# A change to a kernel

A Trainium2 kernel in raw Bass. Each change is traced through the code before it is run; then its result is given, and at the end why.

## The inputs

From the reference program:

~~~python
kernel_name = 'mk_early_fusion_d2_tok_img1024_r4_b6b0b3'
~~~

The reference program's inputs, by name, type and shape:

~~~text
x: float32 [32, 3, 96, 96]
txt: float32 [32, 32, 256]
L0_tok_ln1_g: float32 [768]
L0_tok_ln1_b: float32 [768]
L0_tok_W_proj: float32 [768, 256]
L0_tok_b_proj: float32 [256]
L0_tok_ln2_g: float32 [256]
L0_tok_ln2_b: float32 [256]
L0_tok_cls_token: float32 [1, 1, 256]
L0_tok_pos_emb: float32 [1, 37, 256]
L0_attn_w_qkv: float32 [256, 768]
L0_attn_w_proj: float32 [256, 256]
L0_attn_b_proj: float32 [256]
L0_ffn_Wr: float32 [256, 8]
L0_ffn_W1: float32 [8, 256, 1024]
L0_ffn_W2: float32 [8, 1024, 256]
L1_attn_weight: float32 [4096, 256]
L1_ffn_clip_x: float32 [1]
L1_ffn_clip_down: float32 [1]
L1_ffn_w_gate: float32 [704, 256]
L1_ffn_w_up: float32 [704, 256]
L1_ffn_w_down: float32 [256, 704]
~~~

## The kernel

This version passes the check below. Parts that the changes do not touch are left out, as marked.

~~~python
from contextlib import ExitStack
import concourse.bass as bass
from concourse import mybir
F32 = mybir.dt.float32
F32R = mybir.dt.float32r
BF16 = mybir.dt.bfloat16
I32 = mybir.dt.int32
U32 = mybir.dt.uint32
ALU = mybir.AluOpType
ACT = mybir.ActivationFunctionType
X = mybir.AxisListType.X
EPS = 1e-5
NB = 32
NPT = 36
NT = 69
D = 256
NH = 16
HD = D // NH
HP = 32
PAIRS = NB // 2
SIDE = 6
# ... lines 22 to 26 left out
CH = NH // 4
HALF = 8 * NT
CW = 4 * NT
W2T = 2 * NT
# ... lines 31 to 39 left out
def tokens(nc, k, ins):
    with ExitStack() as ctx:
        sb = lambda n, s, d=F32: ctx.enter_context(nc.sbuf_tensor(n, s, d))
        used = []
        sem = lambda n: used.append(ctx.enter_context(nc.semaphore(n))) or used[-1]
# ... lines 45 to 93 left out
        def _(sp):
            for hh in range(SIDE):
                g, q = hh // 4, hh % 4
                src = ins["x"][:, :, PIX * hh:PIX * hh + PIX, :].rearrange("b c r w -> b c (r w)")
                dst = img[g][32 * q:32 * q + 32].rearrange("b (c r) w -> b c (r w)", c=3)
                sp.dma_start(dst, src).then_inc(s_img[g], 16)
# ... lines 100 to 107 left out
            sp.dma_start(k.H[NPT:NPT + 1, :, :], cls[0:1, :].unsqueeze(1).broadcast_to([1, NB, D])).then_inc(s_cls, 16)
# ... lines 109 to 111 left out
        def _(act):
# ... lines 113 to 118 left out
            act.dma_start(g2[:], row("L0_tok_ln2_g").broadcast_to([NPT, D])).then_inc(s_row, 16)
            act.dma_start(b2[:], row("L0_tok_ln2_b").broadcast_to([NPT, D])).then_inc(s_row, 16)
# ... lines 121 to 124 left out
            for w in range(3):
                for c in range(0, 6, 2):
# ... lines 127 to 130 left out
                    act.activation(xt[w % 2][:, c, :], bk[c % 2][:, 0:384], ACT.Identity,
                                   bias=b1[:, c % 2, c // 2:c // 2 + 1],
                                   scale=g1[:, c % 2, c // 2:c // 2 + 1]).then_inc(s_te[0], 1)
                for e in range(2):
                    act.wait_ge(s_z, 2 * w + e + 1)
                    src = bk[2 + e][:, 0:384].rearrange("p (w h b) -> p w h b", w=2, h=SIDE)
                    for v in range(2):
                        dst = zt[:, e].rearrange("p b (h w) -> p w h b", w=SIDE)[:, 2 * w + v]
                        i = act.activation(dst, src[:, v], ACT.Identity, bias=bp[:, e:e + 1])
                    i.then_inc(s_ze, 1)
            for q in range(NB // 4):
# ... lines 142 to 144 left out
                for j in range(4):
                    b = 4 * q + j
                    i = act.activation(zn[q % 2][:, j, :], bk[2 * (q % 4) + j // 2][0:NPT, D * (j % 2):D * (j % 2) + D],
                                       ACT.Identity, bias=nmr[:, b:b + 1], scale=rs2[:, b:b + 1])
                i.then_inc(s_zn, 1)
        @block.gpsimd
        def _(pool):
# ... lines 152 to 158 left out
            def positions(q):
                pool.wait_ge(s_zg, q + 1)
                pool.tensor_tensor(k.H[0:NPT, 4 * q:4 * q + 4, :], zn[q % 2][:],
                                   pos[:].unsqueeze(1).broadcast_to([NPT, 4, D]), ALU.add).then_inc(s_pos, 1)
# ... lines 163 to 173 left out
        def _(dve):
# ... lines 175 to 188 left out
            for w in range(SIDE):
                for g in range(2):
                    v = img[g][:, :, PIX * w:PIX * w + PIX]
                    o = xn[g][:, w, :].rearrange("p (r x) -> p r x", x=PIX)
                    i = dve.tensor_scalar(o, v, mv[g][:, w, 0:1], rs[g][:, w:w + 1], ALU.subtract, ALU.mult)
# ... lines 194 to 213 left out
            def gain(q):
                dve.wait_ge(s_zn, q + 1)
                z = zn[q % 2][:]
                dve.tensor_tensor(z, z, g2[:].unsqueeze(1).broadcast_to([NPT, 4, D]), ALU.mult).then_inc(s_zg, 1)
# ... lines 218 to 235 left out
                        pe.wait_ge(s_te[c % 2], (n - 2) // 2 + 1)
                    for v in range(2):
                        for g in range(2):
                            src = xn[g][:, 2 * w + v, 128 * c:128 * c + 128]
                            i = pe.transpose(bk[c % 2][:, 192 * v + 128 * g:192 * v + 128 * g + size[g]], src,
                                             k.ident[0:size[g], 0:size[g]])
                    i.then_inc(s_tp, 1)
                pe.wait_ge(s_te[0], 3 * w + 3)
                pe.wait_ge(s_te[1], 3 * w + 3)
                for e in range(2):
                    if w >= 1:
                        pe.wait_ge(s_ze, 2 * (w - 1) + e + 1)
                    for c in range(6):
                        i = pe.matmul(bk[2 + e][:, 0:384], wt[:, c % 2, c // 2, 128 * e:128 * e + 128],
                                      xt[w % 2][:, c, :], start=(c == 0), stop=(c == 5))
                    i.then_inc(s_z, 1)
            pe.wait_ge(s_ze, 6)
            for q in range(NB // 4):
                if q >= 4:
                    pe.wait_ge(s_zn, q - 3)
                for j in range(4):
                    for e in range(2):
                        o = D * (j % 2) + 128 * e
                        i = pe.transpose(bk[2 * (q % 4) + j // 2][0:NPT, o:o + 128], zt[:, e, 4 * q + j, :],
                                         k.ident[:])
                i.then_inc(s_zt, 1)
    clear(nc, used)
def attention_tables(nc, k, ctx):
    sb = lambda n, s, d=F32: ctx.enter_context(nc.sbuf_tensor(n, s, d))
    k.wqk = sb("at_wqk", [128, 2, 2, D])
    k.wv = sb("at_wv", [128, 2, D])
    k.wo = sb("at_wo", [128, CH, D])
    k.bo = sb("at_bo", [128, 2])
    k.vp = [sb(f"at_vp{i}", [NT, 2, NH, HP]) for i in range(2)]
    k.s_at_w = k.sem("s_at_w")
    k.s_at_z = k.sem("s_at_pads_zeroed")
    k.AT_LOADS = 2 * 3 + NH + 1
def attention_zeros(pool, k):
    pool.memset(k.wo[:], 0.0).then_inc(k.s_at_z, 1)
    for q in range(2):
        pool.memset(k.vp[q][:], 0.0).then_inc(k.s_at_z, 1)
def attention_loads(sp, k, ins):
    for c in range(2):
        for t in range(2):
            sp.dma_start(k.wqk[:, c, t, :], ins["L0_attn_w_qkv"][128 * c:128 * c + 128, D * t:D * t + D]
                         ).then_inc(k.s_at_w, 16)
        sp.dma_start(k.wv[:, c, :], ins["L0_attn_w_qkv"][128 * c:128 * c + 128, 2 * D:3 * D]).then_inc(k.s_at_w, 16)
    sp.dma_start(k.bo[:], ins["L0_attn_b_proj"].rearrange("(e p) -> p e", e=2),
                 allow_slow_non_contiguous=True).then_inc(k.s_at_w, 16)
    sp.wait_ge(k.s_at_z, 1)
    for r in range(4):
        for c in range(CH):
            h = 4 * c + r
            sp.dma_start(k.wo[HP * r:HP * r + HD, c, :],
                         ins["L0_attn_w_proj"][HD * h:HD * h + HD, :]).then_inc(k.s_at_w, 16)
def attention(nc, k, ins):
    with ExitStack() as ctx:
        sb = lambda n, s, d=F32: ctx.enter_context(nc.sbuf_tensor(n, s, d))
        used = []
        sem = lambda n: used.append(ctx.enter_context(nc.semaphore(n))) or used[-1]
        two = lambda n, s, d=F32: [sb(f"{n}{i}", s, d) for i in range(2)]
        four = lambda n, s, d=F32: [sb(f"{n}{i}", s, d) for i in range(4)]
        st = two("at_st", [NT, 2, 6])
        mv = two("at_mv", [NT, 2, 2])
        rs = two("at_rs", [NT, 2])
        hn = two("at_hn", [NT, 2, D])
        hT = two("at_hT", [128, 2, W2T])
        qT = two("at_qT", [128, 2, W2T])
        kT = two("at_kT", [128, 2, W2T])
        kd = two("at_kd", [128, 2, 2, W2T])
        par = sb("at_parity", [128, 2])
        eb = four("at_e", [NT, HALF])
        mx = four("at_mx", [NT, 8])
        sm = four("at_sum", [NT, 8])
        rc = four("at_rc", [NT, 8])
        ets = two("at_et", [NT, HALF])
        oT = two("at_oT", [128, CH, W2T])
        pT = two("at_pT", [128, 2, W2T])
        s_par = sem("s_at_parity")
        s_st, s_mv, s_ve, s_rs, s_hn = (sem(f"s_at_{n}") for n in ("stats", "meanvar", "vareps", "rstd", "hn"))
# ... lines 316 to 329 stand in the diff
        def use(i, q, what):
            b = BANK[what]
            if isinstance(i, int):
                n = 2 * i + q
                if n == 0 and what == V:
                    return b, 3
                if n >= LAST and what in (PROJ, BACK):
                    return b, 3 * LAST + 1 + (n - LAST)
                return b, 3 * n + PLACE[what]
            return b, i * 6 + (3 * q + PLACE[what])
        FIRST = {(HT, 0): (0, 0), (K, 0): (0, 1), (HT, 1): (0, 2), (K, 1): (0, 3),
                 (Q, 0): (1, 0), (V, 0): (1, 1), (Q, 1): (1, 2)}
        def unit(i, q, u):
            return i * 8 + (4 * q + u)
        def sample(i, q, j):
            return i * 4 + (2 * q + j)
        def after(i, q):
            return (i, 1) if q == 0 else (i + 1, 0)
        def before(i, q):
            return (i, 0) if q == 1 else (i - 1, 1)
        def drained(eng, u):
            eng.wait_ge(s_drained[u[0]], u[1] + 1)
        def filled(eng, u):
            eng.wait_ge(s_full[u[0]], u[1] + 1)
            return mb[u[0]]
        def all_pairs(eng, pair):
            pair(0, 0, False, True, True)
            pair(0, 1, True, True, True)
            with eng.Fori(1, PAIRS // 2 - 1) as i:
                pair(i, 0, True, True, True)
                pair(i, 1, True, True, True)
            pair(LAST // 2, 0, True, True, False)
            pair(LAST // 2, 1, True, False, False)
        block = ctx.enter_context(nc.Block())
        @block.tensor
        def _(pe):
            def fill(u):
                if u[1] > 0 if isinstance(u[1], int) else True:
                    pe.wait_ge(s_drained[u[0]], u[1])
                return mb[u[0]]
            def turn_tokens(i, q, u):
                pe.wait_ge(s_hn, i * 2 + (q + 1))
                b = fill(u)
                for j in range(2):
                    for c in range(2):
                        o = W2T * c + NT * j
                        x = pe.transpose(b[:, o:o + NT], hn[q][:, j, 128 * c:128 * c + 128], k.ident[0:NT, 0:NT])
                x.then_inc(s_full[u[0]], 1)
            def heads_of(q, what, u):
                b = fill(u)
                for m in range(2):
                    for c in range(2):
                        x = pe.matmul(b[:, W2T * m:W2T * m + W2T], k.wqk[:, c, what - Q, 128 * m:128 * m + 128],
                                      hT[q][:, c, :], start=(c == 0), stop=(c == 1))
                x.then_inc(s_full[u[0]], 1)
            def values(q, u):
                b = fill(u)
                for j in range(2):
                    for c in range(2):
                        x = pe.matmul(b[0:NT, D * j:D * j + D], hT[q][:, c, NT * j:NT * j + NT], k.wv[:, c, :],
                                      start=(c == 0), stop=(c == 1))
                x.then_inc(s_full[u[0]], 1)
            def scores(i, q, j):
# ... lines 393 to 399 stand in the diff
                        rows = slice(32 * r, 32 * r + 32)
                        x = pe.matmul(sc[0:NT, r, W2T * m:W2T * m + W2T].rearrange("p (e t) -> p e t", e=2),
                                      qT[q][rows, m, t:t + NT], kd[q][rows, m, :, t:t + NT], start=True, stop=True)
                x.then_inc(s_S, 1)
            def turn(i, q, j, m):
                n = unit(i, q, 2 * j + m)
                pe.wait_ge(s_nrm, n + 1)
                if m == 1:
                    pe.wait_ge(s_te, n)
                elif not (isinstance(n, int) and n == 0):
                    pe.wait_ge(s_xa, sample(i, q, j))
                for h in range(8):
                    x = pe.transpose(tb[:, h // 4, NT * (h % 4):NT * (h % 4) + NT],
                                     eb[2 * j + m][:, NT * h:NT * h + NT], k.ident[0:NT, 0:NT])
                x.then_inc(s_T, 1)
            def weigh(i, q, j):
                pe.wait_ge(s_te, unit(i, q, 2 * j + 2))
                for m in range(2):
# ... lines 418 to 424 stand in the diff
                pe.wait_ge(s_xa, sample(i, q, 2))
                b = fill(u)
                for e in range(2):
                    for c in range(CH):
                        x = pe.matmul(b[:, W2T * e:W2T * e + W2T], k.wo[:, c, 128 * e:128 * e + 128], oT[q][:, c, :],
                                      start=(c == 0), stop=(c == CH - 1))
                x.then_inc(s_full[u[0]], 1)
            def back(q, up, u):
                drained(pe, up)
                b = fill(u)
                for j in range(2):
                    for e in range(2):
                        o = D * j + 128 * e
                        x = pe.transpose(b[0:NT, o:o + 128], pT[q][:, e, NT * j:NT * j + NT], k.ident[:])
                x.then_inc(s_full[u[0]], 1)
            def pair(i, q, prev, nxt, two_on):
                ni, nq = after(i, q)
                bi, bq = before(i, q)
                turn(i, q, 0, 0)
                if prev:
                    project(bi, bq, use(i, q, PROJ))
                drained(pe, FIRST[V, 0] if isinstance(i, int) and (i, q) == (0, 0) else use(bi, bq, V))
                turn(i, q, 0, 1)
                if nxt:
                    values(nq, use(i, q, V))
                weigh(i, q, 0)
                if nxt:
                    scores(ni, nq, 0)
                if prev:
                    back(bq, use(i, q, PROJ), use(i, q, BACK))
                turn(i, q, 1, 0)
                if two_on:
                    turn_tokens(i + 1, q, use(i, q, HT))
                turn(i, q, 1, 1)
                if two_on:
                    drained(pe, use(i, q, HT))
                    heads_of(q, Q, use(i, q, Q))
                weigh(i, q, 1)
                if nxt:
                    drained(pe, FIRST[Q, 1] if isinstance(i, int) and (i, q) == (0, 0) else use(bi, bq, Q))
                    scores(ni, nq, 1)
                if two_on:
                    heads_of(q, K, use(i, q, K))
            pe.wait_ge(k.s_at_w, 16 * k.AT_LOADS)
            pe.wait_ge(k.s_at_z, 3)
            for q in range(2):
                turn_tokens(0, q, FIRST[HT, q])
                drained(pe, FIRST[HT, q])
                heads_of(q, Q, FIRST[Q, q])
                heads_of(q, K, FIRST[K, q])
                if q == 0:
                    values(0, FIRST[V, 0])
                    drained(pe, FIRST[Q, 0])
                    scores(0, 0, 0)
            scores(0, 0, 1)
            all_pairs(pe, pair)
            end = (PAIRS // 2, 0)
            project(LAST // 2, 1, use(*end, PROJ))
            back(1, use(*end, PROJ), use(*end, BACK))
        @block.scalar
# ... lines 485 to 509 stand in the diff
                bi, bq = before(i, q)
                turned(i, q, 0, 0)
                turned(i, q, 0, 1)
                exps(i, q, 1)
                if prev:
                    with_bias(pT[bq], use(i, q, PROJ))
                out_heads(i, q, 0)
                turned(i, q, 1, 0)
                if two_on:
                    to_sb(hT[q], use(i, q, HT))
                turned(i, q, 1, 1)
                if nxt:
# ... lines 522 to 532 stand in the diff
            with_bias(pT[1], use(PAIRS // 2, 0, PROJ))
        @block.vector
        def _(dve):
            def ln_stats(i, q):
                for j in range(2):
                    x = dve.bn_stats(st[q][:, j, :], k.sample(sample(i, q, j)))
                x.then_inc(s_st, 1)
                dve.wait_ge(s_st, i * 2 + (q + 1))
                dve.sem_inc(k.s_hold, 1)
                for j in range(2):
                    x = dve.bn_aggr(mv[q][:, j, :], st[q][:, j, :])
                x.then_inc(s_mv, 1)
                dve.wait_ge(s_mv, i * 2 + (q + 1))
                dve.tensor_scalar(rs[q][:], mv[q][:, :, 1], EPS, None, ALU.add).then_inc(s_ve, 1)
            def ln_apply(i, q):
                dve.wait_ge(s_rs, i * 2 + (q + 1))
                for j in range(2):
# ... lines 550 to 568 stand in the diff
                    n = unit(i, q, u)
                    dve.wait_ge(s_exp, n + 1)
                    dve.tensor_reduce(sm[u][:], eb[u][:].rearrange("p (h t) -> p h t", h=8), X,
                                      ALU.add).then_inc(s_sum, 1)
                    dve.wait_ge(s_sum, n + 1)
                    dve.reciprocal(rc[u][:], sm[u][:]).then_inc(s_rc, 1)
            def v_pad(q, u):
                b = filled(dve, u)
                dve.tensor_copy(k.vp[q][:, :, :, 0:HD].rearrange("p j h e -> p (j h) e"),
                                b[0:NT, :].rearrange("p (g e) -> p g e", e=HD)).then_inc(s_drained[u[0]], 1)
            def add_proj(i, q, u):
                b = filled(dve, u)
                h = k.samples(sample(i, q, 0), 2)
                dve.tensor_tensor(h, h, b[0:NT, :], ALU.add).then_inc(s_drained[u[0]], 1)
# ... lines 583 to 589 stand in the diff
                if nxt:
                    v_pad(nq, use(i, q, V))
                if two_on:
                    ln_apply(i + 1, q)
# ... lines 594 to 607 stand in the diff
        @block.gpsimd
        def _(pool):
            def ln_rstd(i, q):
                pool.wait_ge(s_ve, i * 2 + (q + 1))
                pool.tensor_tensor(rs[q][:], rs[q][:], k.mhalf[0:NT, 0:2], ALU.pow).then_inc(s_rs, 1)
            def norm(i, q, j):
                for m in range(2):
                    u = 2 * j + m
                    pool.wait_ge(s_rc, unit(i, q, u) + 1)
                    e = eb[u][:].rearrange("p (h t) -> p h t", h=8)
                    pool.tensor_tensor(e, e, rc[u][:].unsqueeze(2).broadcast_to([NT, 8, NT]),
                                       ALU.mult).then_inc(s_nrm, 1)
            def by_parity(q, u):
                drained(pool, u)
                pool.tensor_tensor(kd[q][:], kT[q][:].unsqueeze(2).broadcast_to([128, 2, 2, W2T]),
                                   par[:].unsqueeze(1).unsqueeze(3).broadcast_to([128, 2, 2, W2T]),
                                   ALU.mult).then_inc(s_kd, 1)
            def pair(i, q, prev, nxt, two_on):
                if two_on:
                    ln_rstd(i + 1, q)
                norm(i, q, 1)
                if nxt:
                    norm(*after(i, q), 0)
                if two_on:
                    by_parity(q, use(i, q, K))
            for q in range(2):
                ln_rstd(0, q)
            pool.wait_ge(s_par, 1)
            for q in range(2):
                by_parity(q, FIRST[K, q])
            norm(0, 0, 0)
            all_pairs(pool, pair)
    clear(nc, used)
def route(nc, k, ins):
    G = 8
    GN = NB // G
    OWN = G // 2
    with ExitStack() as ctx:
        sb = lambda n, s, d=F32: ctx.enter_context(nc.sbuf_tensor(n, s, d))
        used = []
        sem = lambda n: used.append(ctx.enter_context(nc.semaphore(n))) or used[-1]
        two = lambda n, s, d=F32: [sb(f"{n}{i}", s, d) for i in range(2)]
        wr = sb("rt_w", [128, 2, NE])
        tri = sb("rt_before", [NT, NT])
        ones = sb("rt_ones", [NT, NT])
        lane = sb("rt_lane", [NT, G, NE])
        lane_i = sb("rt_lane_int", [NT, G, NE], I32)
        keep = sb("rt_same_expert", [NT, NE, G])
        st = two("rt_st", [NT, G, 6])
        mv = two("rt_mv", [NT, G, 2])
        rs = two("rt_rs", [NT, G])
        nm = two("rt_nm", [NT, G])
        xm = [sb(f"rt_x{g}", [NT, G, D]) for g in range(GN)]
        xT = two("rt_xT", [128, 2, 4 * NT])
        mx = sb("rt_max", [NT, G])
        dl = two("rt_less", [NT, G, NE])
        ex = two("rt_exp", [NT, G, NE])
        cand = sb("rt_candidates", [NT, G, NE])
        ix = sb("rt_expert", [NT, G])
        oh = two("rt_onehot", [NT, NE, G])
        seen = two("rt_seen", [NT, NE, G])
        own = sb("rt_own", [NT, NE, G])
        rk = sb("rt_rank", [NT, G])
        kp = sb("rt_keep", [NT, G])
        ad = sb("rt_addr", [NT, G])
        se = sb("rt_sum", [NT, G])
        s_w, s_c, s_st, s_ve, s_rs, s_nm = (sem(f"s_rt_{n}") for n in ("w", "const", "stats", "vareps", "rstd", "nm"))
        s_xa, s_xd, s_T, s_xT, s_lg, s_ch, s_dl, s_e = (
            sem(f"s_rt_{n}") for n in ("x_by_act", "x_by_dve", "turned", "xT", "logits", "step", "less", "exp"))
        s_oh, s_rk, s_sl = (sem(f"s_rt_{n}") for n in ("onehot", "rank", "slot"))
        s_sc = [sem(f"s_rt_scattered{i}") for i in range(2)]
        bk = k.bank
        weights = MlpWeights(nc, k, ins, ctx, sem)
        block = ctx.enter_context(nc.Block())
        def logits_of(g):
            return bk[4 + g % 2][0:NT, 0:G * NE]
        def ranks_of(g):
            return bk[4 + g % 2][0:NT, 256:256 + G * NE]
        @block.sync
        def _(sp):
# ... lines 688 to 732 left out
        def _(act):
            def apply(g):
                act.wait_ge(s_nm, g + 1)
                for j in range(OWN):
                    x = act.activation(xm[g][:, j, :], k.sample(G * g + j), ACT.Identity,
                                       bias=nm[g % 2][:, j:j + 1], scale=rs[g % 2][:, j:j + 1])
                x.then_inc(s_xa, 1)
            def turned(g):
                for h in range(2):
# ... lines 742 to 745 left out
                    act.activation(xT[h][:], k.ps[:, 2 * h:2 * h + 2, 0:4 * NT], ACT.Copy).then_inc(s_xT, 1)
            def exps(g):
                act.wait_ge(s_dl, g + 1)
                act.activation(ex[g % 2][:], dl[g % 2][:], ACT.Exp).then_inc(s_e, 1)
# ... lines 750 to 805 left out
        def _(dve):
# ... lines 807 to 811 left out
            def ln_stats(g):
                for j in range(G):
                    x = dve.bn_stats(st[g % 2][:, j, :], k.sample(G * g + j))
# ... lines 815 to 823 left out
            def ln_apply(g):
# ... lines 825 to 827 left out
                for j in range(OWN, G):
                    x = dve.tensor_scalar(xm[g][:, j, :], k.sample(G * g + j), mv[g % 2][:, j, 0:1],
                                          rs[g % 2][:, j:j + 1], ALU.subtract, ALU.mult)
                x.then_inc(s_xd, 1)
            def route_group(g):
                q = g % 2
                s = slice(G * g, G * g + G)
                across = lambda v: v.unsqueeze(2).broadcast_to([NT, G, NE])
# ... lines 836 to 838 left out
                step(dve.tensor_reduce(mx[:], lg, X, ALU.max))
                x = dve.tensor_tensor(dl[q][:], lg, across(mx[:]), ALU.subtract)
# ... lines 841 to 845 left out
                step(dve.tensor_reduce(ix[:], cand[:], X, ALU.min))
# ... lines 847 to 850 left out
                if g > 0:
                    step(x)
                    before = seen[1 - q][:, :, G - 1:G].broadcast_to([NT, NE, G])
# ... lines 854 to 858 left out
                step(dve.tensor_reduce(rk[:], by_sample(own[:]), X, ALU.add))
# ... lines 860 to 864 left out
                step(dve.tensor_reduce(se[:], ex[q][:], X, ALU.add))
# ... lines 866 to 884 left out
def experts(nc, k, ins):
    R, J = 92, 3
    NF = FF // 128
    with ExitStack() as ctx:
        sb = lambda n, s, d=F32: ctx.enter_context(nc.sbuf_tensor(n, s, d))
        sem = lambda n: ctx.enter_context(nc.semaphore(n))
# ... lines 891 to 993 left out
        def _(act):
            def expert(i, q):
# ... lines 996 to 1000 left out
                act.activation(yT[q][:], k.ps[:, 4:6, 0:CAP], ACT.Copy).then_inc(s_yT, 1)
# ... lines 1002 to 1033 left out
def tied_weights(nc, k, ins, pool, wst, s_in, s_hi, s_lo):
# ... lines 1035 to 1039 left out
    for g in range(4):
# ... lines 1041 to 1045 left out
        pool.tensor_tensor(lo, src, hi, ALU.subtract).then_inc(s_lo, 1)
# ... lines 1047 to 1050 left out
def tied_attention(nc, k, ins):
    with ExitStack() as ctx:
        sb = lambda n, s, d=F32: ctx.enter_context(nc.sbuf_tensor(n, s, d))
        used = []
        sem = lambda n: used.append(ctx.enter_context(nc.semaphore(n))) or used[-1]
# ... lines 1056 to 1070 left out
        eb = four("ta_e", [NT, HALF])
# ... lines 1072 to 1082 left out
        s_yd, s_S, s_exp, s_sum, s_rc, s_nrm, s_T, s_ah, s_al = (
            sem(f"s_ta_{n}") for n in ("ydiag", "scores", "exp", "sum", "recip", "norm", "turned", "at_hi", "at_lo"))
# ... lines 1085 to 1095 left out
        s_st2, s_mv2, s_ve2, s_rs2, s_y2, s_mx, s_z2 = (
            sem(f"s_ta_next_{n}") for n in ("stats", "mv", "vareps", "rstd", "y", "max", "zeroed"))
        sc = k.ps[:, 0:2, :]
# ... lines 1099 to 1110 left out
        def unit(Q, u):
            return Q * 8 + u
# ... lines 1113 to 1119 left out
        def _(pe):
            def front(Q, p):
                pe.wait_ge(s_xn, Q * 2 + (p + 1))
                for c in range(2):
                    for j in range(2):
                        o = W2T * c + NT * j
# ... lines 1126 to 1136 left out
            def scores(Q, u):
                g, p = u // 2, u % 2
                n = unit(Q, u)
                pe.wait_ge(s_yd, Q * 2 + (p + 1))
                if not zero(n):
                    pe.wait_ge(s_exp, n)
                for j in range(2):
                    t = NT * (2 * p + j)
                    for r in range(2):
                        rows = slice(64 * (g % 2) + 32 * r, 64 * (g % 2) + 32 * r + 32)
                        x = pe.matmul(sc[0:NT, r, W2T * j:W2T * j + W2T].rearrange("p (e t) -> p e t", e=2),
                                      yT[rows, g // 2, t:t + NT], yd[rows, g // 2, :, t:t + NT],
                                      start=True, stop=True)
                x.then_inc(s_S, 1)
            def turn(Q, u):
                n = unit(Q, u)
                pe.wait_ge(s_nrm, n + 1)
                if not zero(n):
                    pe.wait_ge(s_al, n)
                for j in range(2):
                    for h in range(4):
                        o = W2T * j + CW * (h // 2) + NT * (h % 2)
                        x = pe.transpose(tb[0:NT, j, NT * h:NT * h + NT], eb[u % 4][:, o:o + NT],
                                         k.ident[0:NT, 0:NT])
                x.then_inc(s_T, 1)
            def weigh(Q, u, c):
                n, p = unit(Q, u), u % 2
# ... lines 1164 to 1174 left out
            def times_w(Q, u, part):
                e, g = u % 2, (u // 2 - 1) % 4
                if e == 0:
                    pe.wait_ge(s_ol, unit(Q, u) * 2 - 1 + part)
# ... lines 1179 to 1193 left out
            def quad(Q, first, nxt):
                for u in range(8):
                    n = unit(Q, u)
# ... lines 1197 to 1201 left out
                    if n2:
                        scores(*n2)
# ... lines 1204 to 1225 left out
            scores(0, 0)
            scores(0, 1)
# ... lines 1228 to 1235 left out
        def _(act):
            def copy(dst, src):
                return act.activation(dst, src, ACT.Copy)
            def turned_tokens(Q, p):
                act.wait_ge(s_F, Q * 2 + (p + 1))
                copy(yT[:, :, W2T * p:W2T * p + W2T],
                     vb[:, 1, 0:2 * W2T].rearrange("p (c t) -> p c t", c=2)).then_inc(s_yT, 1)
            def norm_x(Q, p):
# ... lines 1244 to 1247 left out
                for j in range(2):
                    x = act.activation(xn[p][:, j, :], k.sample(Q * 4 + (2 * p + j)), ACT.Identity,
                                       bias=nm[:, j:j + 1], scale=rs[:, j:j + 1])
                x.then_inc(s_xn, 1)
            def next_y(Q, p):
                act.wait_ge(s_nm2, Q * 2 + (p + 1))
                for j in range(2):
                    x = act.activation(y2[:, j, :], k.sample(Q * 4 + (2 * p + j)), ACT.Identity,
                                       bias=nm2[:, j:j + 1], scale=rs2[:, j:j + 1])
                x.then_inc(s_y2, 1)
            def x_high(Q, p):
# ... lines 1259 to 1261 left out
                copy(xh[:, 2 * p:2 * p + 2, :], xn[p][:]).then_inc(s_xh, 1)
            def exps(Q, u):
                act.wait_ge(s_S, unit(Q, u) + 1)
                act.activation(eb[u % 4][:].rearrange("p (c t) -> p c t", c=2), sc[0:NT, :, 0:CW], ACT.Exp,
                               scale=HD ** -0.5).then_inc(s_exp, 1)
            def turned(Q, u):
                act.wait_ge(s_T, unit(Q, u) + 1)
                copy(ah[u % 2][:].rearrange("p (c t) -> p c t", c=2), tb[0:NT, :, 0:CW]).then_inc(s_ah, 1)
            def values(Q, u, c):
                g, p = u // 2, u % 2
                act.wait_ge(s_av, unit(Q, u) * 2 + (c + 1))
                if c == 0 and p == 0 and not (zero(Q) and g < 2):
                    act.wait_ge(s_Wg, Q * 4 + (g - 1))
                copy(oh[g % 2][:, :, c, W2T * p:W2T * p + W2T].rearrange("p h (j t) -> p j h t", j=2),
                     vb[:, :, 0:CW].rearrange("p j (h t) -> p j h t", h=4)).then_inc(s_oh, 1)
            def product(Q, e):
                act.wait_ge(s_W0 if e == 0 else s_Wg, Q + 1 if e == 0 else Q * 4 + 4)
                copy(wT[:, e, :], wb[e][:, 0:Q4]).then_inc(s_wT[e], 1)
# ... lines 1280 to 1311 left out
        def _(dve):
            def add_rows(Q, p):
                dve.wait_ge(s_yg[p], Q * 32 + 32)
                for j in range(2):
                    h = k.sample(Q * 4 + (2 * p + j))
# ... lines 1317 to 1319 left out
            def ln_stats(Q, p):
# ... lines 1321 to 1323 left out
                for j in range(2):
                    x = dve.bn_stats(st[:, j, :], k.sample(Q * 4 + (2 * p + j)))
# ... lines 1326 to 1339 left out
            def sums(Q, u):
                n = unit(Q, u)
                dve.wait_ge(s_exp, n + 1)
                dve.tensor_reduce(sm[u % 4][:], eb[u % 4][:].rearrange("p (h t) -> p h t", h=8), X,
                                  ALU.add).then_inc(s_sum, 1)
                dve.wait_ge(s_sum, n + 1)
                dve.reciprocal(rc[u % 4][:], sm[u % 4][:]).then_inc(s_rc, 1)
            def turned(Q, u):
                dve.wait_ge(s_ah, unit(Q, u) + 1)
                r = lambda t: t.rearrange("p (c t) -> p c t", c=2)
                dve.tensor_tensor(r(al[u % 2][:]), tb[0:NT, :, 0:CW], r(ah[u % 2][:]),
                                  ALU.subtract).then_inc(s_al, 1)
            def values(Q, u, c):
                g, p = u // 2, u % 2
                dve.wait_ge(s_oh, unit(Q, u) * 2 + (c + 1))
                r = lambda t: t[g % 2][:, :, c, W2T * p:W2T * p + W2T].rearrange("p h (j t) -> p j h t", j=2)
                dve.tensor_tensor(r(ol), vb[:, :, 0:CW].rearrange("p j (h t) -> p j h t", h=4), r(oh),
                                  ALU.subtract).then_inc(s_ol, 1)
# ... lines 1358 to 1361 left out
            def next_stats(Q, p):
# ... lines 1363 to 1365 left out
                for j in range(2):
                    x = dve.bn_stats(st2[:, j, :], k.sample(Q * 4 + (2 * p + j)))
# ... lines 1368 to 1384 left out
            def next_max(Q, p):
                dve.wait_ge(s_y2, Q * 2 + (p + 1))
                dve.tensor_reduce(k.amx[0:NT, bass.ds(Q * 4 + 2 * p, 2)], y2[:], X, ALU.max,
                                  apply_absolute_value=True).then_inc(s_mx, 1)
# ... lines 1389 to 1413 left out
            dve.tensor_reduce(par[:], k.mask[:].rearrange("p (h e) -> p e h", e=2), X, ALU.add).then_inc(s_par, 1)
# ... lines 1415 to 1431 left out
        def _(pool):
# ... lines 1433 to 1449 left out
            def x_low(Q, p):
                pool.wait_ge(s_xh, Q * 2 + (p + 1))
                v = slice(2 * p, 2 * p + 2)
                pool.tensor_tensor(xl[:, v, :], xn[p][:], xh[:, v, :], ALU.subtract).then_inc(s_xl, 1)
            def by_parity(Q, p):
                pool.wait_ge(s_yT, Q * 2 + (p + 1))
                cols = slice(W2T * p, W2T * p + W2T)
                pool.tensor_tensor(yd[:, :, :, cols],
                                   yT[:, :, cols].unsqueeze(2).broadcast_to([128, 2, 2, W2T]),
                                   par[:].unsqueeze(1).unsqueeze(3).broadcast_to([128, 2, 2, W2T]),
                                   ALU.mult).then_inc(s_yd, 1)
            def norm(Q, u):
                pool.wait_ge(s_rc, unit(Q, u) + 1)
                e = eb[u % 4][:].rearrange("p (h t) -> p h t", h=8)
                pool.tensor_tensor(e, e, rc[u % 4][:].unsqueeze(2).broadcast_to([NT, 8, NT]),
                                   ALU.mult).then_inc(s_nrm, 1)
            def quad(Q, first, nxt):
                for u in range(8):
                    n1 = later(Q, u, 1)
                    if n1:
                        norm(*n1)
# ... lines 1471 to 1495 left out
            norm(0, 0)
# ... lines 1497 to 1517 left out
class MlpWeights:
# ... lines 1519 to 1532 left out
    def load(self, sp):
# ... lines 1534 to 1540 left out
        for j, n in enumerate(("x", "down")):
            sp.dma_start(self.clip[:, j:j + 1], self.ins[f"L1_ffn_clip_{n}"].rearrange("(a b) -> a b", a=1)
                         .broadcast_to([128, 1])).then_inc(self.s_clip, 16)
# ... lines 1544 to 1549 left out
    def scales(self, dve):
        k = self.k
        dve.wait_ge(self.s_w, 80)
        for w, s in ((self.wg, k.sg), (self.wu, k.su), (self.wd, self.sd)):
            x = dve.tensor_reduce(s[:], w[:], X, ALU.max, apply_absolute_value=True)
# ... lines 1555 to 1566 left out
    def rounded(self, act, t):
# ... lines 1568 to 1571 left out
        for j in range(m):
            x = act.activation(w[:, j, :], w[:, j, :], ACT.Identity, bias=self.magic[:, 0:1],
                               scale=self.inv[:, o + j:o + j + 1])
        x.then_inc(self.s_r, 1)
    def whole(self, act):
        act.wait_ge(self.s_r, 3)
        for w, b in ((self.wg, self.wgb), (self.wu, self.wub), (self.wd, self.wdb)):
            act.activation(b[:].rearrange("p m d -> p (m d)"), w[:].rearrange("p m d -> p (m d)"), ACT.Identity,
                           bias=self.magic[:, 1:2]).then_inc(self.s_q, 1)
# ... lines 1581 to 1593 left out
    def turn_down(self, pe):
# ... lines 1595 to 1603 left out
        for c in range(2):
            x = pe.matmul(k.bank[6][0:NT, 128 * c:128 * c + 128], self.sd[:, c:c + 1].broadcast_to([128, NT]),
                          k.ident[:], start=True, stop=True)
        x.then_inc(self.s_T, 1)
    def turned(self, act, t):
        w, bkb = (self.k.wgT, self.k.wuT)[t], [b.bitcast(BF16) for b in self.k.bank]
        act.wait_ge(self.s_T, t + 1)
        for c in range(2):
            x = act.activation(w[:, c, :], bkb[6 + c][:, 0:FI], ACT.Copy)
        x.then_inc(self.s_e, 1)
    def turned_down(self, act):
        k, bkb = self.k, [b.bitcast(BF16) for b in self.k.bank]
        act.wait_ge(self.s_T, 3)
        act.activation(k.wdT[:, 0:4, :].rearrange("p m d -> p (m d)"), bkb[6][:, 0:4 * D], ACT.Copy)
        act.activation(k.wdT[:, 4, :], bkb[7][:, 0:D], ACT.Copy)
        act.activation(k.wdT[0:PART[-1], 5, :], bkb[7][0:PART[-1], D:2 * D], ACT.Copy).then_inc(self.s_e, 1)
        act.wait_ge(self.s_T, 4)
        act.activation(k.srow[:], k.bank[6][0:NT, 0:D], ACT.Copy)
def mlp(nc, k, ins, out):
# ... lines 1623 to 1625 left out
    with ExitStack() as ctx:
        sb = lambda n, s, d=F32: ctx.enter_context(nc.sbuf_tensor(n, s, d))
        sem = lambda n: ctx.enter_context(nc.semaphore(n))
# ... lines 1629 to 1639 left out
        with ExitStack() as c2:
            s_g, s_gd, s_i = (sem(f"s_ml_{n}") for n in ("gmax", "over_partitions", "inverse"))
            with nc.Block() as block:
                @block.vector
                def _(dve):
                    dve.tensor_reduce(gmx[:], k.amx[:], X, ALU.max).then_inc(s_g, 1)
# ... lines 1646 to 1657 left out
        with ExitStack() as c2:
# ... lines 1659 to 1662 left out
            magic = c2.enter_context(nc.sbuf_tensor("ml_magic", [128, 2], F32))
            s_z, s_q0, s_q1, s_q2, s_xb, s_T, s_xT, s_gate, s_up, s_gt, s_h, s_mx, s_g, s_gd = (
                sem(f"s_mg_{n}") for n in ("zero", "scaled", "clipped", "rounded", "xb", "turned", "xT", "gate", "up", "silu", "h", "max",
                                           "gmax", "scale"))
            with nc.Block() as block:
# ... lines 1668 to 1716 left out
                def _(act):
                    def rounded(i, q):
                        act.wait_ge(s_q1, i * 2 + (q + 1))
                        act.activation(xq[q][:], xq[q][:], ACT.Identity, bias=magic[0:NT, 0:1]).then_inc(s_q2, 1)
                    def whole(i, q):
# ... lines 1722 to 1725 left out
                        act.activation(xb[q][:], xq[q][:], ACT.Identity, bias=magic[0:NT, 1:2]).then_inc(s_xb, 1)
                    def turned(i, q):
                        n = i * 2 + q
                        act.wait_ge(s_T, n + 1)
                        for c in range(2):
                            x = act.activation(xT[q][:, c, :].rearrange("p (j t) -> p j t", j=G),
                                               bkb[c][:, 0:G * (NT + 1)].rearrange("p (j t) -> p j t", j=G)[:, :, 0:NT],
                                               ACT.Copy)
                        x.then_inc(s_xT, 1)
                    def group(i, q, nxt):
                        n = i * 2 + q
                        ahead = (i, 1) if q == 0 else (i + 1, 0)
                        for m in range(MI):
# ... lines 1739 to 1743 left out
                            act.activation(gt[m % 2][0:p, :], bk[2 + m % 2][0:p, 0:GT], ACT.Silu,
                                           scale=sg[0:p, m:m + 1]).then_inc(s_gt, 1)
# ... lines 1746 to 1763 left out
                def _(dve):
                    def scaled(i, q):
                        if not (isinstance(i, int) and i == 0):
                            dve.wait_ge(s_xb, i * 2 + (q - 1))
                        for j in range(G):
                            b = i * (2 * G) + (q * G + j)
                            x = dve.tensor_scalar(xq[q][:, j, :], k.sample(b), k.mv[:, bass.ds(b, 1), 0],
                                                  k.rs[:, bass.ds(b, 1)], ALU.subtract, ALU.mult)
# ... lines 1772 to 1775 left out
                    def largest(i, q, m):
                        r = (i * 2 + q) * MI + m
                        dve.wait_ge(s_h, r + 1)
                        dve.tensor_reduce(hmx[0:PART[m], bass.ds(r, 1)],
                                          hh[0:PART[m], m, bass.ds(i * (2 * GT) + q * GT, GT)], X, ALU.max,
                                          apply_absolute_value=True).then_inc(s_mx, 1)
# ... lines 1782 to 1805 left out
                    dve.wait_ge(s_mx, GN * MI)
                    dve.tensor_reduce(gmx[:], hmx[:], X, ALU.max).then_inc(s_g, 1)
# ... lines 1808 to 1812 left out
        with ExitStack() as c2:
# ... lines 1814 to 1816 left out
            magic = c2.enter_context(nc.sbuf_tensor("ml_magic2", [128, 1], F32))
# ... lines 1818 to 1820 left out
            with nc.Block() as block:
# ... lines 1822 to 1865 left out
                def _(act):
                    act.wait_ge(s_z, 1)
                    def whole(i, q):
# ... lines 1869 to 1872 left out
                        act.activation(hb[q][:, :, :, 0:NT].rearrange("p m j t -> p (m j) t"),
                                       hq[q][:].rearrange("p m (j t) -> p (m j) t", j=G), ACT.Identity,
                                       bias=magic[:, 0:1]).then_inc(s_hb, 1)
# ... lines 1876 to 1897 left out
def build(nc, ins, out):
    with ExitStack() as ctx:
        sb = lambda n, s, d=F32: ctx.enter_context(nc.sbuf_tensor(n, s, d))
        sem = lambda n: ctx.enter_context(nc.semaphore(n))
        k = Shared()
        k.ps = ctx.enter_context(nc.psum_tensor("ps", [128, 8, 512], F32))
        k.bank = [k.ps[:, b, :] for b in range(8)]
        k.H = sb("H", [NT, NB, D])
        k.sample = lambda b: k.H[:, bass.ds(b, 1), :].rearrange("p a d -> p (a d)")
# ... lines 1907 to 1910 left out
        k.sem = sem
# ... lines 1912 to 1937 left out
def constants(nc, k, sem):
    s_zero = sem("s_ident_zeroed")
    s_mask = sem("s_mask_step")
    with nc.Block() as block:
        @block.gpsimd
        def _(pool):
# ... lines 1944 to 1946 left out
            pool.affine_select(out=k.mask[:], in_=k.mask[:], compare_op=ALU.is_ge, fill=0.0, base=0,
                               pattern=[[-HD, 8]], channel_multiplier=1).then_inc(s_mask, 1)
            pool.wait_ge(s_mask, 2)
            pool.affine_select(out=k.mask[:], in_=k.mask[:], compare_op=ALU.is_ge, fill=0.0, base=HD - 1,
                               pattern=[[HD, 8]], channel_multiplier=-1)
# ... lines 1952 to 1974 left out
~~~

## The check

Each version is built for the chip and then run in the instruction-level simulator with its race detector on. The run must end, and the outputs must be finite and agree with the reference within bounds. A version can fail by a data race, a semaphore race, a deadlock, NaN or inf, wrong values, a read of memory that it has not written, or a refusal by the build. The simulator fills memory that was never written with NaN and refuses most reads of bytes that still belong to an earlier tile. The race detector takes semaphore waits and drains, with what follows from them, as order. Queue order serves between TensorE's matmuls and transposes, except in the row-tile case below; on another engine it does not order a compute instruction's write after an earlier compute instruction's read, whatever the distance. It also counts as data races, when nothing orders them, two engines on one PSUM bank and 32-partition quadrant, reads included; two matmuls from different row tiles of one tiling mode into one bank and quadrant; and two Pool instructions in which different Q7 cores both read or both write the same 16 partitions, the cores being counted from each operand's start partition. A wait on an engine's compute instruction covers its earlier compute instructions. Most reads of SBUF or PSUM bytes last written under another tensor's name are refused, padding included.

## Change 1, to the kernel above

~~~diff
--- before.py
+++ after.py
@@ -316,14 +316,15 @@
         s_full = [sem(f"s_at_bank_full{i}") for i in range(2)]
         s_drained = [sem(f"s_at_bank_drained{i}") for i in range(2)]
         s_kd = sem("s_at_kd")
-        s_S, s_mx, s_sub, s_exp, s_sum, s_rc, s_nrm = (
-            sem(f"s_at_{n}") for n in ("scores", "max", "sub", "exp", "sum", "recip", "norm"))
+        s_S, s_mx, s_exp, s_sum, s_rc, s_nrm = (
+            sem(f"s_at_{n}") for n in ("scores", "least", "exp", "sum", "recip", "norm"))
         s_T, s_te, s_PV, s_xa = (sem(f"s_at_{n}") for n in ("turned", "turned_sb", "pv", "out_sb"))
         sc = k.ps[:, 0:4, 0:2 * W2T]
         tb = k.ps[0:NT, 4:6, 0:CW]
         vb = k.ps[:, 4:6, CW:CW + W2T]
         mb = [k.bank[6], k.bank[7]]
         LAST = PAIRS - 1
+        NEG = -HD ** -0.5
         HT, Q, K, V, PROJ, BACK = range(6)
         BANK = {HT: 0, K: 0, PROJ: 0, Q: 1, V: 1, BACK: 1}
         PLACE = {PROJ: 3, HT: 4, K: 5, V: 2, BACK: 3, Q: 4}
@@ -393,7 +394,7 @@
                 pe.wait_ge(s_kd, i * 2 + (q + 1))
                 n = unit(i, q, 2 * j)
                 if not (isinstance(n, int) and n == 0):
-                    pe.wait_ge(s_sub, n)
+                    pe.wait_ge(s_exp, n)
                 t = NT * j
                 for m in range(2):
                     for r in range(4):
@@ -418,7 +419,7 @@
                     for c in range(2):
                         for r in range(4):
                             x = pe.matmul(vb[HP * r:HP * r + HP, m, NT * c:NT * c + NT],
-                                          k.vp[q][:, j, 8 * m + 4 * c + r, :],
+                                          k.vp[q][:, j, 8 * c + 4 * m + r, :],
                                           ets[m][:, CW * c + NT * r:CW * c + NT * r + NT], start=True, stop=True)
                 x.then_inc(s_PV, 1)
             def project(i, q, u):
@@ -485,25 +486,32 @@
         def _(act):
             def copy(dst, src):
                 return act.activation(dst, src, ACT.Copy)
-            def to_sb(dst, u):
+            def to_sb(dst, u, scale=1.0):
                 b = filled(act, u)
-                copy(dst[:].rearrange("p c t -> p (c t)"), b[:, 0:2 * W2T]).then_inc(s_drained[u[0]], 1)
+                act.activation(dst[:].rearrange("p c t -> p (c t)"), b[:, 0:2 * W2T], ACT.Copy,
+                               scale=scale).then_inc(s_drained[u[0]], 1)
             def with_bias(dst, u):
                 b = filled(act, u)
                 for e in range(2):
                     x = act.activation(dst[:, e, :], b[:, W2T * e:W2T * e + W2T], ACT.Identity, bias=k.bo[:, e:e + 1])
                 x.then_inc(s_drained[u[0]], 1)
             def exps(i, q, j):
-                for m in range(2):
-                    e = eb[2 * j + m]
-                    act.wait_ge(s_sub, unit(i, q, 2 * j + m) + 1)
-                    act.activation(e[:], e[:], ACT.Exp, scale=HD ** -0.5).then_inc(s_exp, 1)
+                for a in range(2):
+                    u = 2 * j + a
+                    act.wait_ge(s_mx, unit(i, q, u) + 1)
+                    for c in range(2):
+                        for h in range(4):
+                            g, o = h // 2, 2 * c + h % 2
+                            x = act.activation(eb[u][:, NT * (4 * c + h):NT * (4 * c + h) + NT],
+                                               sc[0:NT, 2 * a + g, NT * o:NT * o + NT], ACT.Exp, scale=-1.0,
+                                               bias=mx[u][:, 4 * g + o:4 * g + o + 1])
+                    x.then_inc(s_exp, 1)
             def turned(i, q, j, m):
                 act.wait_ge(s_T, unit(i, q, 2 * j + m) + 1)
                 copy(ets[m][:].rearrange("p (c t) -> p c t", c=2), tb).then_inc(s_te, 1)
             def out_heads(i, q, j):
                 act.wait_ge(s_PV, sample(i, q, j) + 1)
-                copy(oT[q][:, :, NT * j:NT * j + NT].rearrange("p (m c) t -> p m c t", m=2),
+                copy(oT[q][:, :, NT * j:NT * j + NT].rearrange("p (c m) t -> p m c t", m=2),
                      vb.rearrange("p m (c t) -> p m c t", c=2)).then_inc(s_xa, 1)
             def pair(i, q, prev, nxt, two_on):
                 ni, nq = after(i, q)
@@ -522,11 +530,11 @@
                     exps(ni, nq, 0)
                 out_heads(i, q, 1)
                 if two_on:
-                    to_sb(qT[q], use(i, q, Q))
+                    to_sb(qT[q], use(i, q, Q), NEG)
                     to_sb(kT[q], use(i, q, K))
             for q in range(2):
                 to_sb(hT[q], FIRST[HT, q])
-                to_sb(qT[q], FIRST[Q, q])
+                to_sb(qT[q], FIRST[Q, q], NEG)
                 to_sb(kT[q], FIRST[K, q])
             exps(0, 0, 0)
             all_pairs(act, pair)
@@ -550,19 +558,12 @@
                     x = dve.tensor_scalar(hn[q][:, j, :], k.sample(sample(i, q, j)), mv[q][:, j, 0:1],
                                           rs[q][:, j:j + 1], ALU.subtract, ALU.mult)
                 x.then_inc(s_hn, 1)
-            def less_max(i, q, j):
-                for m in range(2):
-                    u = 2 * j + m
-                    n = unit(i, q, u)
-                    if m == 0:
-                        dve.wait_ge(s_S, sample(i, q, j) + 1)
-                    s = sc[0:NT, :, W2T * m:W2T * m + W2T].rearrange("p r (e t) -> p r e t", e=2)
-                    x = mx[u][:].rearrange("p (r e) -> p r e", r=4)
-                    dve.tensor_reduce(x, s, X, ALU.max).then_inc(s_mx, 1)
-                    dve.wait_ge(s_mx, n + 1)
-                    e = eb[u][:].rearrange("p (r e t) -> p r e t", r=4, e=2)
-                    dve.tensor_tensor(e, s, x.unsqueeze(3).broadcast_to([NT, 4, 2, NT]),
-                                      ALU.subtract).then_inc(s_sub, 1)
+            def least(i, q, j):
+                dve.wait_ge(s_S, sample(i, q, j) + 1)
+                for a in range(2):
+                    dve.tensor_reduce(mx[2 * j + a][:].rearrange("p (r h) -> p r h", r=2),
+                                      sc[0:NT, 2 * a:2 * a + 2, :].rearrange("p r (h t) -> p r h t", h=4),
+                                      X, ALU.min).then_inc(s_mx, 1)
             def sums(i, q, j):
                 for m in range(2):
                     u = 2 * j + m
@@ -583,7 +584,7 @@
             def pair(i, q, prev, nxt, two_on):
                 ni, nq = after(i, q)
                 bi, bq = before(i, q)
-                less_max(i, q, 1)
+                least(i, q, 1)
                 if two_on:
                     ln_stats(i + 1, q)
                 sums(i, q, 1)
@@ -594,14 +595,14 @@
                 if prev:
                     add_proj(bi, bq, use(i, q, BACK))
                 if nxt:
-                    less_max(ni, nq, 0)
+                    least(ni, nq, 0)
                     sums(ni, nq, 0)
             dve.tensor_reduce(par[:], k.mask[:].rearrange("p (h e) -> p e h", e=2), X, ALU.add).then_inc(s_par, 1)
             for q in range(2):
                 ln_stats(0, q)
                 ln_apply(0, q)
             v_pad(0, FIRST[V, 0])
-            less_max(0, 0, 0)
+            least(0, 0, 0)
             sums(0, 0, 0)
             all_pairs(dve, pair)
             add_proj(LAST // 2, 1, use(PAIRS // 2, 0, BACK))
~~~

### Trace

1. The diff, hunk by hunk.
   - Semaphores: `s_sub` goes, `s_mx` is renamed "least", and `NEG = -HD ** -0.5` is added.
   - `scores` (PE): the guard on banks 0 to 3 becomes `pe.wait_ge(s_exp, n)`.
   - `weigh`: the `k.vp` head index becomes `8 * c + 4 * m + r`.
   - ACT `to_sb`: takes a scale, used as NEG for `qT`.
   - ACT `exps`: reads PSUM `sc` with bias `mx[u]`, writes `eb[u]` in eight 69-column pieces, and waits on `s_mx`.
   - ACT `out_heads`: the `oT` view becomes `(c m)`.
   - DVE: `less_max` becomes `least`, two MIN reductions over bank pairs into `mx`. Three call sites are renamed.

2. Head layout in PSUM. `scores` writes `sc[0:NT, r, W2T * m ...]` with e inside, so bank r, slot o = 2m+e (69 columns each) holds head 8m+2r+e. `exps` for a, c, h reads bank 2a+h//2, slot 2c+h%2, which is head 8c+2(2a+h//2)+h%2 = 8c+4a+h. It lands at `eb` position 4c+h. Example: a=1, c=1, h=3 reads bank 3, slot 3, head 15, at position 7. First case: a=0, c=0, h=0 gives bank 0, slot 0, head 0. All four slots of both banks of the unit are covered once, so all 552 columns of `eb[u]` are written.

3. Does the later path agree with that head order? `turn` puts position h at `tb[:, h // 4, NT * (h % 4)]`, and `turned` copies it to `ets[m]` column 276c+69r for position 4c+r, head 8c+4m+r. `weigh` uses `k.vp[q][:, j, 8 * c + 4 * m + r, :]`, the same head. Its output is `vb` row block r, bank m, column block c. `wo` stores head 4c'+r in chunk c', so head 8c+4m+r needs c' = 2c+m. The view "p (c m) t -> p m c t" with m=2 gives exactly 2c+m. The order agrees end to end.

4. Sign and scale. `qT` holds -0.25·q, so `sc` holds s' = -0.25·s. `least` takes min s' = -0.25·max s. The activation gives exp(-s' + min s') = exp(0.25·(s - max s)), at most 1. The old code gave the same, and 0.25 is a power of two, so scaling loses nothing. `mx` is viewed "(r h)" with r=2, h=4, index 4g+o; the bias column is `4 * g + o`. The reduction input is `sc[0:NT, 2a:2a+2, :]`, 276 = 4·69 columns per bank, giving [69, 2, 4]. The shapes match and no column is unwritten: four slots come from m, e in {0,1}.

5. Operand legality. ACT reads fp32 PSUM and takes a [69,1] SBUF pointer bias; the Trainium skill's ScalarE page gives func(scale·in + bias) with immediate or per-partition pointers. DVE reduces one PSUM input into SBUF, as before. Copy with an immediate scale of -0.25 falls under the same affine form.

6. Do DVE and ACT meet in a bank? For a=0 DVE reads banks 0,1 and then increments `s_mx`; ACT waits `unit + 1` before reading those banks. DVE meanwhile reads banks 2,3 for a=1, and ACT reaches them only after the second increment. The old column split would have collided here, but the split by bank pairs keeps them apart.

7. Can PE overwrite `sc` too early? `scores(0,0,1)` has n = 2 and waits `s_exp` >= 2, meaning both units of sample 0. ACT waited on `s_mx` 2 first, so the DVE reads are covered too. A middle trip, `scores(ni,nq,0)` after pair (3,0), has n = unit(3,1,0) = 28, which counts all units through `exps(3,0,1)` (24+4). The last is `scores` of (7,1,1), n = 62, with the same meaning. Each bank r still receives only row tile r. The increment sits on the last of eight activations, and a wait on it covers the earlier ones.

8. `mx` is newly read by ACT, so is its rewrite by DVE ordered? `least(ni,nq,0)` waits `s_S`, whose PE instruction waited `s_exp` past `exps(i,q,1)` and so past `exps(i,q,0)`, the last reader of `mx[0]` and `mx[1]`. For j=1, `scores(ni,nq,1)` waits past `exps(ni,nq,0)`, which follows `exps(i,q,1)` on ACT. Closed for all four buffers.

9. `eb` is now first written by ACT. The earlier accesses to `eb[u]` by other engines are the DVE sums, the Pool norm and the PE turn. `exps(ni,nq,0)` comes after `turned(i,q,0,0)` and `turned(i,q,0,1)`, which waited `s_T`; turn waited `s_nrm`, norm waited `s_rc`, and the reciprocal waited `s_sum`. For j=1, `exps(i,q,1)` follows the previous pair's `turned(...,1,*)`. ACT's own waits supply the order. The readers `sums` wait `s_exp` as before.

10. Does the stronger wait make a cycle? At `scores(ni,nq,0)` PE needs `exps(i,q,1)`; ACT gets there after the two turned(0) copies, whose PE turns were issued earlier in the pair, and DVE issues `least(i,q,1)` first in its pair. At `scores(ni,nq,1)` PE needs `exps(ni,nq,0)`; ACT needs `turned(i,q,1,1)` and `to_sb(hT)`, both fed by earlier PE work, and DVE `least(ni,nq,0)` after `v_pad`, `ln_apply` and `add_proj`; the PE fills of `v_pad` and `add_proj` precede it too, and `ln_apply` waits for Pool's `ln_rstd`, the first call in Pool's pair. `out_heads(i,q,1)` and the `qT`, `kT` copies stand after `exps` on ACT and are not needed by that PE step. Prologue: PE reaches `scores(0,0,1)` after both q rounds of heads, ACT has its six copies and then `exps(0,0,0)`, and DVE does `v_pad` then `least`. No cycle appears. The last pairs have `nxt` False on all engines, so totals are 128 for both `s_mx` and `s_exp`.

11. Leftovers. No printed line still names `s_sub` or `less_max`. `qT` is read only by `scores`. `s_mx` has one incrementer, DVE, and one waiter, ACT.

12. Weighing: every new access found an ordering line. The riskiest is ACT reading `sc` while DVE still reduces the other half; the bank-pair split with `act.wait_ge(s_mx, unit(i, q, u) + 1)` closes it. The remaining doubt is how the builder treats a scaled Copy. The forecast is a pass.

Verdict before the run: it passes the check (chance of passing: 90 in 100).

### Result

The version passed the check. It also gave the right result on a Trainium2 chip.

## Why change 1 passed

A near version failed with a data race:

~~~text
PsumBankConflict: PSUM bank conflict (core 0): Activation READ(ps) and the earlier DVE READ(ps) both use PSUM bank 0, partitions 0-31, and nothing orders them: the earlier instruction is DVE instruction #157 and engine Activation is only synchronized with DVE instructions through #156.
Prior Instruction I-2049 : DVE TensorReduce out=[dt.float32@at_mx1_set:[[8, 69], [1, 8]]] in=[dt.float32@ps_set+138:[[4096, 69], [512, 4], [69, 2], [1, 69]]] op=AluOpType.min axis=AxisListType.X  update:S[s_at_least]++1
[cut]
~~~

From that version to this one:

~~~diff
--- before.py
+++ after.py
@@ -420,5 +420,5 @@
                         for r in range(4):
                             x = pe.matmul(vb[HP * r:HP * r + HP, m, NT * c:NT * c + NT],
-                                          k.vp[q][:, j, 8 * m + 4 * c + r, :],
+                                          k.vp[q][:, j, 8 * c + 4 * m + r, :],
                                           ets[m][:, CW * c + NT * r:CW * c + NT * r + NT], start=True, stop=True)
                 x.then_inc(s_PV, 1)
@@ -497,11 +497,13 @@
                 x.then_inc(s_drained[u[0]], 1)
             def exps(i, q, j):
-                for m in range(2):
-                    u = 2 * j + m
+                for a in range(2):
+                    u = 2 * j + a
                     act.wait_ge(s_mx, unit(i, q, u) + 1)
-                    for h in range(8):
-                        o = W2T * m + NT * (h % 2)
-                        x = act.activation(eb[u][:, NT * h:NT * h + NT], sc[0:NT, h // 2, o:o + NT], ACT.Exp,
-                                           scale=-1.0, bias=mx[u][:, h:h + 1])
+                    for c in range(2):
+                        for h in range(4):
+                            g, o = h // 2, 2 * c + h % 2
+                            x = act.activation(eb[u][:, NT * (4 * c + h):NT * (4 * c + h) + NT],
+                                               sc[0:NT, 2 * a + g, NT * o:NT * o + NT], ACT.Exp, scale=-1.0,
+                                               bias=mx[u][:, 4 * g + o:4 * g + o + 1])
                     x.then_inc(s_exp, 1)
             def turned(i, q, j, m):
@@ -510,5 +512,5 @@
             def out_heads(i, q, j):
                 act.wait_ge(s_PV, sample(i, q, j) + 1)
-                copy(oT[q][:, :, NT * j:NT * j + NT].rearrange("p (m c) t -> p m c t", m=2),
+                copy(oT[q][:, :, NT * j:NT * j + NT].rearrange("p (c m) t -> p m c t", m=2),
                      vb.rearrange("p m (c t) -> p m c t", c=2)).then_inc(s_xa, 1)
             def pair(i, q, prev, nxt, two_on):
@@ -558,12 +560,9 @@
                 x.then_inc(s_hn, 1)
             def least(i, q, j):
-                for m in range(2):
-                    u = 2 * j + m
-                    n = unit(i, q, u)
-                    if m == 0:
-                        dve.wait_ge(s_S, sample(i, q, j) + 1)
-                    s = sc[0:NT, :, W2T * m:W2T * m + W2T].rearrange("p r (e t) -> p r e t", e=2)
-                    x = mx[u][:].rearrange("p (r e) -> p r e", r=4)
-                    dve.tensor_reduce(x, s, X, ALU.min).then_inc(s_mx, 1)
+                dve.wait_ge(s_S, sample(i, q, j) + 1)
+                for a in range(2):
+                    dve.tensor_reduce(mx[2 * j + a][:].rearrange("p (r h) -> p r h", r=2),
+                                      sc[0:NT, 2 * a:2 * a + 2, :].rearrange("p r (h t) -> p r h t", h=4),
+                                      X, ALU.min).then_inc(s_mx, 1)
             def sums(i, q, j):
                 for m in range(2):
~~~

The likeliest break was a PSUM bank shared by DVE and ACT. In the near version each unit `m` took columns `W2T * m` of all four banks: `least` incremented `s_mx` after the first unit, ACT passed `unit(i, q, u) + 1` and read bank 0, while DVE's second reduction, into `at_mx1` from `ps_set+138`, still read bank 0. The message names that pair: ACT was synchronized only through #156, the DVE read is #157. The rule is in the check and on the Trainium skill's PSUM page: two engines on one bank and 32-partition quadrant collide, reads included.

Here the unit is a bank pair. `sc[0:NT, 2 * a:2 * a + 2, :]` puts the first reduction in banks 0 and 1 and the second in 2 and 3; `exps` reads `sc[0:NT, 2 * a + g, ...]`, so after one increment it touches only 0 and 1, and the second wait guards 2 and 3. PE returns only after `pe.wait_ge(s_exp, n)`.

The regrouping changes head order to 8c+4a+h. `8 * c + 4 * m + r` in `weigh` and `"p (c m) t -> p m c t"` in `out_heads` follow it, matching `wo` chunk 2c+m.

The trace in hindsight. The forecast was right. Step 6 decided it: it found the bank-pair split and said the old column split would have collided, which the near run confirms; steps 2 and 3 settle the head order. One sentence of step 10 is false, the one that gives the totals. Recounted: position 7 of unit a=1 is head 15; 28 = 3·8+4 and 62 = 7·8+4+2; `s_mx` and `s_exp` each end at 64, for 32 samples of two units each and one increment a unit.

`unit` gives 8 per i and i runs to 7, so step 10's "totals are 128 for both `s_mx` and `s_exp`" is false: each is 64. The same sentence says that the last pairs have `nxt` False, but only `pair(LAST // 2, 1, True, False, False)` does. No wait depends on either. The pass settles step 12's doubt about a scaled Copy.

To carry over. When one engine's reduction over PSUM is split into units with an increment each, and another engine reads after each increment, check that the units divide by bank and not by columns within the banks, then follow the changed order to every later index.
